# Cross-attention phase: per-tile context loads, one batch further ahead, with a re-spaced projection schedule

A Trainium2 kernel in raw Bass, reviewed for correctness before it was run.

## The reference

~~~python
import numpy as np
import jax
import jax.numpy as jnp
def _softmax(x, axis=-1):
    return jax.nn.softmax(x, axis=axis)
def _gelu(x):
    return jax.nn.gelu(x, approximate=True)
def _silu(x):
    return jax.nn.silu(x)
def _sigmoid(x):
    return jax.nn.sigmoid(x)
def _layernorm(x, axis=-1, eps=1e-05):
    m = jnp.mean(x, axis=axis, keepdims=True)
    v = jnp.var(x, axis=axis, keepdims=True)
    return (x - m) / jnp.sqrt(v + eps)
def _scatter_add(tgt, idx, src, axis=0):
    return tgt.at[idx].add(src)
def _segment_sum(src, seg, n):
    return jax.ops.segment_sum(src, seg, n)
kernel_name = 'mk_pixart_seq_d1_seqx_r2_87c654'
def setup_inputs(seed: int=0):
    np.random.seed(seed)
    _w = jnp.asarray
    def _rec_inputs():
        import jax
        import jax.numpy as jnp
        _rk = jax.random.key(seed)
        x = -0.0002928 + 1 * jax.random.normal(jax.random.fold_in(_rk, 1), (16, 224, 512), jnp.float32)
        _lenS = 224 - jax.random.randint(jax.random.fold_in(_rk, 7), (16,), 0, max(1, 224 // 4) + 1, jnp.int32)
        _lenS2 = 750 - jax.random.randint(jax.random.fold_in(_rk, 8), (16,), 0, max(1, 750 // 4) + 1, jnp.int32)
        cond_1024 = 0.0061147 + 1.02565 * jax.random.normal(jax.random.fold_in(_rk, 11), (16, 512), jnp.float32)
        _ctx_1024P = jax.random.normal(jax.random.fold_in(_rk, 12), (16, 16, 512), jnp.float32)
        _ctx_1024c = jax.random.dirichlet(jax.random.fold_in(_rk, 512), 0.3 * jnp.ones((16,), jnp.float32), (16, 750))
        _ctx_1024t = jnp.einsum('bsk,bkd->bsd', _ctx_1024c, _ctx_1024P)
        _ctx_1024t = _ctx_1024t * jax.lax.rsqrt(jnp.mean(jnp.square(_ctx_1024t)) + 1e-12) * 0.953939
        ctx_1024 = -0.00265004 + 0.998804 * (_ctx_1024t + 0.3 * jax.random.normal(jax.random.fold_in(_rk, 612), (16, 750, 512), jnp.float32))
        return (x, cond_1024, ctx_1024)
    x, cond_1024, ctx_1024 = _rec_inputs()
    def _L0_xcond_setup():
        import jax, jax.numpy as jnp
        import numpy as np
        LN_EPS = 1e-06
        def _ln(x):
            mu = jnp.mean(x, axis=-1, keepdims=True)
            var = jnp.var(x, axis=-1, keepdims=True)
            return (x - mu) * jax.lax.rsqrt(var + LN_EPS)
        key = jax.random.key(seed)
        H, NH = (512, 16)
        B, N, S = (4, 512, 77)
        MLP = int(H * 4.0)
        ks = jax.random.split(key, 20)
        s = 1.0 / np.sqrt(H)
        return {'x': jax.random.normal(ks[0], (B, N, H), jnp.float32), 'c': jax.random.normal(ks[1], (B, H), jnp.float32), 'context': jax.random.normal(ks[2], (B, S, H), jnp.float32), 'W_mod': jax.random.normal(ks[3], (H, 6 * H), jnp.float32) * s, 'b_mod': jnp.zeros((6 * H,), jnp.float32), 'W_qkv': jax.random.normal(ks[4], (H, 3 * H), jnp.float32) * s, 'b_qkv': jnp.zeros((3 * H,), jnp.float32), 'W_proj': jax.random.normal(ks[5], (H, H), jnp.float32) * s, 'b_proj': jnp.zeros((H,), jnp.float32), 'W_qc': jax.random.normal(ks[6], (H, H), jnp.float32) * s, 'b_qc': jnp.zeros((H,), jnp.float32), 'W_kvc': jax.random.normal(ks[7], (H, 2 * H), jnp.float32) * s, 'b_kvc': jnp.zeros((2 * H,), jnp.float32), 'W_cproj': jax.random.normal(ks[8], (H, H), jnp.float32) * s, 'b_cproj': jnp.zeros((H,), jnp.float32), 'W_mlp1': jax.random.normal(ks[9], (H, MLP), jnp.float32) * s, 'b_mlp1': jnp.zeros((MLP,), jnp.float32), 'W_mlp2': jax.random.normal(ks[10], (MLP, H), jnp.float32) * (1.0 / np.sqrt(MLP)), 'b_mlp2': jnp.zeros((H,), jnp.float32)}
    _L0_xcond_all = _L0_xcond_setup()
    _L0_xcond_in = {k: v for k, v in _L0_xcond_all.items() if k in ('W_mod', 'b_mod', 'W_qkv', 'b_qkv', 'W_proj', 'b_proj', 'W_qc', 'b_qc', 'W_kvc', 'b_kvc', 'W_cproj', 'b_cproj', 'W_mlp1', 'b_mlp1', 'W_mlp2', 'b_mlp2')}
    del _L0_xcond_all
    return {'x': x, 'cond_1024': cond_1024, 'ctx_1024': ctx_1024, 'L0_xcond_W_mod': _L0_xcond_in['W_mod'], 'L0_xcond_b_mod': _L0_xcond_in['b_mod'], 'L0_xcond_W_qkv': _L0_xcond_in['W_qkv'], 'L0_xcond_b_qkv': _L0_xcond_in['b_qkv'], 'L0_xcond_W_proj': _L0_xcond_in['W_proj'], 'L0_xcond_b_proj': _L0_xcond_in['b_proj'], 'L0_xcond_W_qc': _L0_xcond_in['W_qc'], 'L0_xcond_b_qc': _L0_xcond_in['b_qc'], 'L0_xcond_W_kvc': _L0_xcond_in['W_kvc'], 'L0_xcond_b_kvc': _L0_xcond_in['b_kvc'], 'L0_xcond_W_cproj': _L0_xcond_in['W_cproj'], 'L0_xcond_b_cproj': _L0_xcond_in['b_cproj'], 'L0_xcond_W_mlp1': _L0_xcond_in['W_mlp1'], 'L0_xcond_b_mlp1': _L0_xcond_in['b_mlp1'], 'L0_xcond_W_mlp2': _L0_xcond_in['W_mlp2'], 'L0_xcond_b_mlp2': _L0_xcond_in['b_mlp2']}
def reference(x, cond_1024, ctx_1024, L0_xcond_W_mod, L0_xcond_b_mod, L0_xcond_W_qkv, L0_xcond_b_qkv, L0_xcond_W_proj, L0_xcond_b_proj, L0_xcond_W_qc, L0_xcond_b_qc, L0_xcond_W_kvc, L0_xcond_b_kvc, L0_xcond_W_cproj, L0_xcond_b_cproj, L0_xcond_W_mlp1, L0_xcond_b_mlp1, L0_xcond_W_mlp2, L0_xcond_b_mlp2):
    import jax
    import jax.numpy as jnp
    def _L0_xcond_ref(x, c, context, W_mod, b_mod, W_qkv, b_qkv, W_proj, b_proj, W_qc, b_qc, W_kvc, b_kvc, W_cproj, b_cproj, W_mlp1, b_mlp1, W_mlp2, b_mlp2):
        import jax, jax.numpy as jnp
        import numpy as np
        LN_EPS = 1e-06
        def _ln(x):
            mu = jnp.mean(x, axis=-1, keepdims=True)
            var = jnp.var(x, axis=-1, keepdims=True)
            return (x - mu) * jax.lax.rsqrt(var + LN_EPS)
        B, N, H = x.shape
        NH = 16
        hd = H // NH
        scale = hd ** (-0.5)
        c_proj = jax.nn.silu(c) @ W_mod + b_mod
        shift_a, scale_a, gate_a, shift_m, scale_m, gate_m = jnp.split(c_proj, 6, axis=-1)
        def modulate(t, shift, sc):
            return t * (1 + sc[:, None]) + shift[:, None]
        x_norm = modulate(_ln(x), shift_a, scale_a)
        qkv = x_norm @ W_qkv + b_qkv
        q, k, v = jnp.split(qkv, 3, axis=-1)
        q = q.reshape(B, N, NH, hd).transpose(0, 2, 1, 3)
        k = k.reshape(B, N, NH, hd).transpose(0, 2, 1, 3)
        v = v.reshape(B, N, NH, hd).transpose(0, 2, 1, 3)
        attn_w = jax.nn.softmax(jnp.einsum('bhqd,bhkd->bhqk', q, k) * scale, axis=-1)
        attn_out = jnp.einsum('bhqk,bhkd->bhqd', attn_w, v)
        attn_out = attn_out.transpose(0, 2, 1, 3).reshape(B, N, H)
        attn_out = attn_out @ W_proj + b_proj
        x = x + gate_a[:, None] * attn_out
        S = context.shape[1]
        q_c = _ln(x) @ W_qc + b_qc
        kv_c = _ln(context) @ W_kvc + b_kvc
        k_c, v_c = jnp.split(kv_c, 2, axis=-1)
        q_c = q_c.reshape(B, N, NH, hd).transpose(0, 2, 1, 3)
        k_c = k_c.reshape(B, S, NH, hd).transpose(0, 2, 1, 3)
        v_c = v_c.reshape(B, S, NH, hd).transpose(0, 2, 1, 3)
        c_attn_w = jax.nn.softmax(jnp.einsum('bhqd,bhsd->bhqs', q_c, k_c) * scale, axis=-1)
        c_attn_out = jnp.einsum('bhqs,bhsd->bhqd', c_attn_w, v_c)
        c_attn_out = c_attn_out.transpose(0, 2, 1, 3).reshape(B, N, H)
        c_attn_out = c_attn_out @ W_cproj + b_cproj
        x = x + c_attn_out
        x_norm2 = modulate(_ln(x), shift_m, scale_m)
        h = jax.nn.gelu(x_norm2 @ W_mlp1 + b_mlp1)
        h = h @ W_mlp2 + b_mlp2
        x = x + gate_m[:, None] * h
        return x
    x = _L0_xcond_ref(x, cond_1024, ctx_1024, L0_xcond_W_mod, L0_xcond_b_mod, L0_xcond_W_qkv, L0_xcond_b_qkv, L0_xcond_W_proj, L0_xcond_b_proj, L0_xcond_W_qc, L0_xcond_b_qc, L0_xcond_W_kvc, L0_xcond_b_kvc, L0_xcond_W_cproj, L0_xcond_b_cproj, L0_xcond_W_mlp1, L0_xcond_b_mlp1, L0_xcond_W_mlp2, L0_xcond_b_mlp2)
    return x
_drawn_inputs = setup_inputs
def setup_inputs(seed=0):
    import zlib
    import numpy as np
    out = dict(_drawn_inputs(seed))
    spreads = {'L0_xcond_b_mod': (0.0, 0.1),
     'L0_xcond_b_qkv': (0.0, 0.1),
     'L0_xcond_b_proj': (0.0, 0.1),
     'L0_xcond_b_qc': (0.0, 0.571),
     'L0_xcond_b_kvc': (0.0, 0.1),
     'L0_xcond_b_cproj': (0.0, 0.1),
     'L0_xcond_b_mlp1': (0.0, 0.1),
     'L0_xcond_b_mlp2': (0.0, 0.1)}
    factors = {}
    for name, (base, spread) in spreads.items():
        noise = np.random.default_rng([zlib.crc32(name.encode()), seed]).standard_normal(out[name].shape)
        drawn = base * np.exp(spread * noise) if base else spread * noise
        out[name] = jnp.asarray(drawn.astype(out[name].dtype))
    for name, factor in factors.items():
        out[name] = (out[name] * factor).astype(out[name].dtype)
    return out
~~~

## The kernel before

This version passed the check below.

Parts that the change does not touch are left out, as marked.

~~~python
from contextlib import ExitStack
import concourse.bass as bass
from concourse import mybir
ALU = mybir.AluOpType
ACT = mybir.ActivationFunctionType
F32 = mybir.dt.float32
F32R = mybir.dt.float32r
AX_X = mybir.AxisListType.X
P = 128
B, N, H = 16, 224, 512
S = 750
NH, HD = 16, 32
MLP = 4 * H
KC = H // P
HPG = P // HD
QT, QN = 2, N // 2
ST, SN = 6, S // 6
SHALF = (4 * SN, 2 * SN)
TERMS = 3
SCALE = float(HD) ** -0.5
EPS = 1e-6
RING = 4
SHIFT_A, SCALE_A, GATE_A, SHIFT_M, SCALE_M, GATE_M = range(6)
class Batch:
# ... lines 25 to 27 left out
    def plus(self, d):
        return Batch(self.c + d, self.i)
    def index(self):
        return self.i * 2 + self.c
    def n(self, per, k):
        return self.i * (2 * per) + (self.c * per + k)
    def pair(self, per, k=0):
        return self.i * per + ((self.c // 2) * per + k)
def wait(eng, sem, value):
    if not (isinstance(value, int) and value <= 0):
        eng.wait_ge(sem, value)
def product(pe, out, lhs, rhs, first, last):
    pe.matmul(out, lhs[0], rhs[1], start=first, stop=False)
    pe.matmul(out, lhs[1], rhs[0], start=False, stop=False)
    return pe.matmul(out, lhs[0], rhs[0], start=False, stop=last)
def alloc(nc, ctx, phase):
    def sb(name, shape, dt=F32):
        return ctx.enter_context(nc.sbuf_tensor(f"{phase}_{name}", shape, dt))
    def ps(name, shape=(P, 512)):
        return ctx.enter_context(nc.psum_tensor(f"{phase}_{name}", list(shape), F32))
    sems = []
    def sem(name):
        sems.append(nc.alloc_semaphore(f"{phase}_{name}"))
# ... lines 51 to 76 left out
def condition_phase(nc, cond_t, w_mod, b_mod, gates, mod_t, ident, parts, columns):
    NM = 6 * H
    with ExitStack() as ctx:
# ... lines 80 to 95 left out
        ORDER = [SHIFT_A, SCALE_A, SHIFT_M, SCALE_M, GATE_A, GATE_M]
# ... lines 97 to 102 left out
        def _(sp):
            sp.dma_start(c_in[:], cond_t).then_inc(cond_in, 16)
            sp.dma_start(bm[:], b_mod.rearrange("(a n) -> a n", a=1).broadcast_to([B, NM])).then_inc(bm_in, 16)
            for t, (src, st, _, _, _) in enumerate(views):
                wait(sp, low_done, t - RING + 1)
                sp.dma_start(st, src).then_inc(w_in[t % RING], 16)
            for dst, src in columns:
                sp.dma_start(dst, src).then_inc(columns_in, 16)
            for m in ORDER:
                sp.dma_start(wm[:, m], w_mod[:, m * H:(m + 1) * H].rearrange("(k p) n -> p k n", p=P)).then_inc(wm_in[m], 16)
# ... lines 113 to 118 left out
        def _(act):
            act.wait_ge(cond_in, 16)
            act.activation(c_exp[:], c_in[:], ACT.Exp, scale=-1.0).then_inc(exp_done, 1)
            for t, (_, st, hi, _, f) in enumerate(views):
                act.wait_ge(w_in[t % RING], 16 * (t // RING + 1))
                act.activation(hi, st, ACT.Identity, scale=f).then_inc(high_done, 1)
        @block.vector
        def _(dve):
# ... lines 127 to 130 left out
            dve.wait_ge(inv_done, 1)
            dve.tensor_tensor(c_silu[:], c_in[:], c_inv[:], ALU.mult).then_inc(silu_done, 1)
            for t, (_, st, hi, lo, f) in enumerate(views):
                dve.wait_ge(high_done, t + 1)
# ... lines 135 to 167 left out
def load_phase(nc, phase, parts, columns):
    with ExitStack() as ctx:
# ... lines 170 to 176 left out
        def _(sp):
            for t, (src, st, _, _, _) in enumerate(views):
                wait(sp, low_done, t - RING + 1)
                sp.dma_start(st, src).then_inc(w_in[t % RING], 16)
            for dst, src in columns:
                sp.dma_start(dst, src).then_inc(columns_in, 16)
            sp.wait_ge(columns_in, 16 * len(columns))
        @block.scalar
# ... lines 185 to 194 left out
def self_phase(nc, x, cond_t, w_mod, b_mod, w_qkv, b_qkv_t, w_proj, b_proj, w_qc, b_qc_t, gates, x1, qc, mod_t, ident, select, neg_half, eps):
    with ExitStack() as ctx:
# ... lines 197 to 260 left out
        STACK = 16 * HPG * TERMS
        block = ctx.enter_context(nc.Block())
        def bodies(eng, body):
            body(Batch(0), True, True, False, False)
            body(Batch(1), True, True, True, False)
# ... lines 266 to 270 left out
            body(Batch(B), False, False, True, True)
        def far(b):
            return not (isinstance(b.i, int) and b.c > B - 3)
        FILL = [[("tx1", 1, 0), ("c", 0, 0), ("c", 0, 1)], [("c", 1, 0)], [("c", 1, 1)], [("k", 0, 0), ("k", 0, 1)],
# ... lines 275 to 281 left out
        def _(sp):
            def load_x(b):
                wait(sp, xT_ps, b.n(2, 0))
                sp.dma_start(x_in[:], x[bass.ds(b.index(), 1)].rearrange("a (t p) n -> p (a t) n", p=QN)).then_inc(x_loaded, 16)
            def stack(b, low_done, src, dst, sems, terms):
                sp.wait_ge(low_done, b.n(2, 2))
                for j in range(HPG):
                    for r in range(TERMS):
                        sp.dma_start(dst[HD * r:HD * r + HD, b.par, j].bitcast(F32),
                                     src[terms[r]][HD * j:HD * j + HD].bitcast(F32)).then_inc(sems[b.par], 16)
            def load_res(b):
                wait(sp, yT_ps, b.n(2, 0))
                sp.dma_start(x_res[:], x[bass.ds(b.index(), 1)].rearrange("a (t p) n -> p (a t) n", p=QN)).then_inc(res_loaded, 16)
                wait(sp, gated, b.n(2, 0))
                sp.dma_start(gate[:], gates[0, bass.ds(b.index(), 1)].broadcast_to([QN, H])).then_inc(gate_loaded, 16)
            def store_x1(b):
                for t in range(QT):
                    sp.wait_ge(summed, b.n(2, t + 1))
                    sp.dma_start(x1[bass.ds(b.index(), 1), t * QN:(t + 1) * QN].rearrange("a p n -> p (a n)"), y[:, t]).then_inc(x1_out, 16)
            def store_qc(b):
                sp.wait_ge(c_l, b.n(2, 2))
                for s in range(2):
                    sp.dma_start(qc[bass.ds(b.index(), 1), s].rearrange("a (g p) n -> p (a g) n", p=P), natq[s][:].bitcast(F32)).then_inc(qc_out, 16)
            def body(b, att, nxt, prv, old):
                a, z = b.plus(1), b.plus(-1)
# ... lines 307 to 326 left out
        def _(pe):
            def trans(src, c, ready, b, done):
                pe.wait_ge(ready, b.n(2, 2))
                for k in range(2):
# ... lines 331 to 333 left out
                last.then_inc(done, 1)
            def channels(c, m, w, first_chunk, src, done):
                at = (first_chunk + m) * P
                for k in range(KC):
                    last = product(pe, pj_ps[c][:, m * N:(m + 1) * N], (w[0][:, k, at:at + P], w[1][:, k, at:at + P]),
                                   (src[0][:, k], src[1][:, k]), k == 0, k == KC - 1)
                if m == 1:
                    last.then_inc(done, 1)
            def tokens(t, part, w, at, src, done):
                for k in range(2 * part, 2 * part + 2):
                    last = product(pe, pj_ps[t][0:QN, :], tuple(s[:, k, t * QN:(t + 1) * QN] for s in src),
                                   (w[0][:, k, at:at + H], w[1][:, k, at:at + H]), k == 0, k == KC - 1)
                if part == 1:
                    last.then_inc(done, 1)
            def score(b, h):
# ... lines 349 to 353 left out
                for t in range(QT):
                    last = pe.matmul(sc_ps[h % 2][0:QN, t * N:(t + 1) * N], qst[:, b.par, j, g, t * QN:(t + 1) * QN],
                                     kst[:, b.par, j, g, :], start=True, stop=True)
                last.then_inc(scored, 1)
            def trans_p(b, h):
# ... lines 359 to 380 left out
            def spread(b, g):
                pe.wait_ge(rT_done, b.n(KC, g + 1))
                pe.matmul(or_ps[:, R0:R0 + N], select[:], rT[:], start=True, stop=True).then_inc(rb_ps, 1)
            def fill(kind, c, part, o, b, att, nxt, prv, old):
                a, z, y2 = b.plus(1), b.plus(-1), b.plus(-2)
# ... lines 386 to 482 left out
        def _(dve):
            def stats(b, src, ready, value, st, mv, s_stats, s_mv):
                for t in range(QT):
                    wait(dve, ready, value(t))
                    last = dve.bn_stats(st[:, t], src[:, t])
                last.then_inc(s_stats, 1)
                dve.wait_ge(s_stats, b.n(1, 1))
# ... lines 490 to 496 left out
            def modulate(b, c):
# ... lines 498 to 500 left out
                for k in range(2):
                    m = 2 * c + k
                    last = dve.tensor_scalar(xv[:, m], tx_ps[:, k * N:(k + 1) * N], mod_t[:, KC + m, bass.ds(b.index(), 1)],
                                             mod_t[:, m, bass.ds(b.index(), 1)], ALU.mult, ALU.add)
                last.then_inc(xT_v, 1)
            def lows(b, c, high, low, bias, first_chunk, dst=nat):
# ... lines 507 to 525 left out
            def row_max(b, h):
                dve.wait_ge(scored, b.n(NH, h + 1))
                wait(dve, exped, b.n(NH, h - 1))
                dve.tensor_reduce(nmax[:, h % 2], sc_ps[h % 2][0:QN, 0:QT * N].rearrange("p (t k) -> p t k", t=QT), AX_X, ALU.max,
                                  negate=True).then_inc(maxed, 1)
            def copy_p(b, h):
                dve.wait_ge(pT_ps, b.n(NH, h + 1))
# ... lines 533 to 545 left out
            def body(b, att, nxt, prv, old):
                a, z, far_b = b.plus(1), b.plus(-1), b.plus(2)
                for h in range(NH):
# ... lines 549 to 578 left out
                    if prv and h == 4:
                        low_o(z, 0)
                        low_o(z, 1)
                    if far(b) and h == 6:
                        stats(far_b, x_in, x_loaded, lambda t: far_b.n(16, 0), st1, mv1, stats1, mvs1)
                    if far(b) and h == 8:
                        neg_mean(far_b, mv1, rs1, nm1, rstd1, nmr1)
                    if prv and h == 10:
# ... lines 587 to 609 left out
        def _(act):
            def apply_ln(b, t, src, dst, rs, nm, s_nmr, s_out):
                act.wait_ge(s_nmr, b.n(1, 1))
                act.activation(dst[:, t], src[:, t], ACT.Identity, bias=nm[:, t:t + 1], scale=rs[:, t:t + 1]).then_inc(s_out, 1)
            def high_x(b):
                act.wait_ge(xT_v, b.n(2, 2))
# ... lines 616 to 653 left out
            def body(b, att, nxt, prv, old):
                a, z = b.plus(1), b.plus(-1)
                for h in range(NH):
# ... lines 657 to 664 left out
                    for kind, c, part, o in fills(b, h, nxt, prv, old):
# ... lines 666 to 677 left out
                        if kind == "c" and part == 1:
                            if c == 0 and att:
                                act.wait_ge(q_stacked[b.par], b.pair(STACK, STACK))
                            if c == 0 and not att:
                                act.wait_ge(qc_out, o.n(32, 0))
                            highs(o, c, c_ps, c_h, bqcs, 2 * c, natq)
# ... lines 684 to 691 left out
                    if prv and h == 3:
                        highs_o(z, 0)
                        highs_o(z, 1)
                    if far(b) and h in (9, 10):
                        apply_ln(b.plus(2), h - 9, x_in, x_in, rs1, nm1, nmr1, xhat1)
                    for t in range(QT) if prv and h == 11 else ():
# ... lines 698 to 717 left out
        def _(pool):
# ... lines 719 to 734 left out
            def body(b, att, nxt, prv, old):
                a, z = b.plus(1), b.plus(-1)
                if nxt:
                    low_x(a)
                if far(b):
                    rstd(b.plus(2), mv1, ve1, rs1, mvs1, vareps1, rstd1)
                if prv:
# ... lines 742 to 749 left out
def cross_phase(nc, ctx_in_dram, w_kvc, b_kvc_t, qc, o_dram, ident, neg_half, eps):
    with ExitStack() as ctx:
        sb, ps, sem = alloc(nc, ctx, "cross")
        ROWS = TERMS * HD + 2
        wkv = [sb(f"wkv_{s}", [P, KC, 2 * H], F32R) for s in "hl"]
        bkv = sb("bkv", [P, 2 * KC])
        c_in = sb("c_in", [SN, ST, H])
        load_phase(nc, "cross", [(w_kvc, wkv[0], wkv[1], 1.0)],
                   [(bkv[:], b_kvc_t), (c_in[:], ctx_in_dram[0].rearrange("(t p) n -> p t n", p=SN))])
        kst = sb("kst", [ROWS, KC, HPG, S], F32R)
        qst = sb("qst", [ROWS, KC, HPG, N], F32R)
        nat = [sb(f"nat_{s}", [P, KC, S], F32R) for s in "hl"]
        cT = [sb(f"cT_{s}", [P, KC, S], F32R) for s in "hl"]
        vt = sb("vt", [SN, 2, ST, H])
        prT = sb("prT", [SN, HPG + 1, ST, N])
        ou = sb("ou", [P, 2, N])
        part = sb("part", [SN, 2, N])
        psum = sb("psum", [SN, HPG + 1, N])
        ones = sb("ones", [SN, HD])
        nmax = sb("nmax", [QN, 2, QT, HPG])
        nsplit = sb("nsplit", [QN, 2, QT, 2, HPG], F32R)
        mrow = sb("mrow", [2 * HPG, N], F32R)
        rb = sb("rb", [P, N])
        st = sb("st", [SN, ST, 6])
        turn = sb("turn", [1, 1])
        mv = sb("mv", [SN, ST, 2])
        ve, rs, nm = sb("ve", [SN, ST]), sb("rs", [SN, ST]), sb("nm", [SN, ST])
        sc_ps = [ps(f"sc_ps{i}", (P, 1024)) for i in range(QT)]
        tr_ps = [ps(f"tr_ps{i}") for i in range(2)]
        pj_ps = ps("pj_ps")
        or_ps = ps("or_ps")
        SC0 = 512 - SHALF[0]
        R0 = 256
        M0 = 768
        c_loaded, stats_done, mvs, vareps, rstd, nmr, chat = (sem(s) for s in ("c_loaded", "stats_done", "mvs", "vareps", "rstd", "nmr", "chat"))
        cT_ps, cT_h, cT_l = sem("cT_ps"), sem("cT_h"), sem("cT_l")
        k_ps, k_h, k_l = sem("k_ps"), sem("k_h"), sem("k_l")
        v_ps, v_done = sem("v_ps"), sem("v_done")
        k_stacked = [sem(f"k_stacked{g}") for g in range(KC)]
        q_stacked = [sem(f"q_stacked{g}") for g in range(KC)]
        scored_t = [sem(f"scored_t{t}") for t in range(QT)]
        maxed, m_ps, m_h, m_l, m_row, m_in = (sem(s) for s in ("maxed", "m_ps", "m_h", "m_l", "m_row", "m_in"))
        st_ps, exped, pre_summed, p_summed, constant = (sem(s) for s in ("st_ps", "exped", "pre_summed", "p_summed", "constant"))
        pv_done, sum_ps, inverted, o_done = (sem(s) for s in ("pv_done", "sum_ps", "inverted", "o_done"))
        o_out = [sem(f"o_out{i}") for i in range(2)]
        STACK, QSTACK = 16 * HPG * TERMS, 16 * TERMS
        HALVES = ((0, SHALF[0]), (SHALF[0], SHALF[1]))
        KHALVES = ((0, 376), (376, S - 376))
        FILL = [[("k", 0, 0)], [("k", 0, 1)], [], [("k", 1, 0)], [("k", 1, 1)],
                [("k", 2, 0)], [], [("k", 2, 1)], [("k", 3, 0)], [("k", 3, 1)],
                [("v", 0), ("c", 0)], [("v", 1), ("c", 1)], [("v", 2), ("c", 2)],
                [("v", 3), ("c", 3)], [("v", 4), ("c", 4)], [("v", 5), ("c", 5)]]
        ORDER = [f for step in FILL for f in step if f[0] != "c"]
        LAG = 6
        block = ctx.enter_context(nc.Block())
        def bodies(eng, body):
            body(Batch(0), True, True, False)
            body(Batch(1), True, True, True)
            with eng.Fori(0, (B - 4) // 2) as i:
                body(Batch(2, i), True, True, True)
                body(Batch(3, i), True, True, True)
            body(Batch(B - 2), True, True, True)
            body(Batch(B - 1), True, False, True)
            body(Batch(B), False, False, True)
        def far(b):
            return not (isinstance(b.i, int) and b.c > B - 3)
        def exists(b, kind):
            at = 2 if not isinstance(b.i, int) else b.c
            return {"k": at < B - 1, "v": at < B - 1, "c": at < B - 2}[kind]
        OF = {"k": 1, "v": 1, "c": 2}
        def fill_at(b, h, kinds):
            return [(f, b) for f in FILL[h] if f[0] in kinds and exists(b, f[0])]
        def bank_free(b, fill):
            before = [(b.plus(-1), f) for f in ORDER if exists(b.plus(-1) if isinstance(b.i, int) else b, f[0])]
            before += [(b, f) for f in ORDER[:ORDER.index(fill)] if exists(b, f[0])]
            o, (kind, *where) = before[-1]
            o = o.plus(OF[kind])
            if kind == "k":
                return k_l, o.n(2 * KC, 2 * where[0] + where[1] + 1)
            return v_done, o.n(ST, where[0] + 1)
        STEP = {f[1]: h for h, step in enumerate(FILL) for f in step if f[0] == "c"}
        def t_scores(b):
            return not isinstance(b.i, int) or b.c >= 0
        def tile_at(h):
            return [f[1] for f in FILL[h % NH] if f[0] == "c"]
        def bank(h, c):
            return tr_ps[(3 * h + c + sum(len(tile_at(i)) for i in range(h))) % 2]
        def late(b, h, att, prv):
            if h >= LAG:
                return [(b, h - LAG)] if att else []
            return [(b.plus(-1), h - LAG + NH)] if prv else []
        def slot(h):
            return HPG if h % (2 * HPG) == HPG else h % HPG
        def late_group(b, h, att, prv):
            if h % HPG != (LAG + HPG) % HPG:
                return []
            g = (h - LAG - HPG) // HPG
            if g >= 0:
                return [(b, g)] if att else []
            return [(b.plus(-1), g + KC)] if prv else []
        @block.sync
        def _(sp):
            def load_c(b):
                wait(sp, cT_ps, b.n(ST, 0))
                sp.dma_start(c_in[:], ctx_in_dram[bass.ds(b.index(), 1)].rearrange("a (t p) n -> p (a t) n", p=SN)).then_inc(c_loaded, 16)
            def load_q(b, g):
                wait(sp, st_ps, b.n(3 * NH, 3 * HPG * (g + 1) - 3 * NH))
                for r, s in enumerate((0, 0, 1)):
                    src = qc[bass.ds(b.index(), 1), s, g * P:(g + 1) * P].rearrange("a (j d) t -> d (a j) t", d=HD)
                    sp.dma_start(qst[HD * r:HD * r + HD, g].bitcast(F32), src).then_inc(q_stacked[g], 16)
            def stack_k(b, g):
                sp.wait_ge(k_l, b.n(2 * KC, 2 * g + 2))
                wait(sp, st_ps, b.n(3 * NH, 3 * HPG * (g + 1) - 3 * NH))
                for j in range(HPG):
                    for r, s in enumerate((0, 1, 0)):
                        sp.dma_start(kst[HD * r:HD * r + HD, g, j].bitcast(F32),
                                     nat[s][HD * j:HD * j + HD, g].bitcast(F32)).then_inc(k_stacked[g], 16)
            def place_maxima(b, g):
                sp.wait_ge(m_row, b.n(QT * KC, QT * (g + 1)))
                sp.dma_start(qst[TERMS * HD:ROWS, g].bitcast(F32), mrow[:].bitcast(F32)).then_inc(m_in, 16)
            def body(b, att, nxt, prv):
                a = b.plus(1)
                if far(b):
                    load_c(b.plus(2))
                for g in (2, 3, 0, 1):
                    o = b if g >= 2 else a
                    if (att and not first(b)) if g >= 2 else nxt:
                        load_q(o, g)
                        stack_k(o, g)
                    if att:
                        place_maxima(b, (g + 2) % KC)
            def first(b):
                return isinstance(b.i, int) and b.c == 0
            load_c(Batch(1))
            for g in range(KC):
                load_q(Batch(0), g)
            for g in range(KC):
                stack_k(Batch(0), g)
            bodies(sp, body)
        @block.tensor
        def _(pe):
            def fill_(body_b, fill):
                if fill[0] != "c":
                    wait(pe, *bank_free(body_b, fill))
                kind, *where = fill
                b = body_b.plus(OF[kind])
                if kind == "c":
                    t, = where
                    pe.wait_ge(chat, b.n(ST, t + 1))
                    wait(pe, cT_l, b.n(ST, t))
                    if t_scores(body_b):
                        pe.wait_ge(exped, body_b.n(3 * NH, 3 * (STEP[t] - LAG) + 2))
                    for k in range(KC):
                        last = pe.transpose(tr_ps[1][:, k * SN:(k + 1) * SN], c_in[:, t, k * P:(k + 1) * P], ident[0:SN, 0:SN])
                    last.then_inc(cT_ps, 1)
                if kind == "k":
                    g, half = where
                    pe.wait_ge(cT_l, b.n(ST, ST if half else 4))
                    c0, cn = KHALVES[half]
                    for k in range(KC):
                        last = product(pe, pj_ps[:, 0:cn], tuple(w[:, k, g * P:(g + 1) * P] for w in wkv),
                                       tuple(c[:, k, c0:c0 + cn] for c in cT), k == 0, k == KC - 1)
                    last.then_inc(k_ps, 1)
                if kind == "v":
                    t, = where
                    pe.wait_ge(cT_l, b.n(ST, t + 1))
                    for k in range(KC):
                        last = product(pe, pj_ps[0:SN, :], tuple(c[:, k, t * SN:(t + 1) * SN] for c in cT),
                                       tuple(w[:, k, H:2 * H] for w in wkv), k == 0, k == KC - 1)
                    last.then_inc(v_ps, 1)
            def turn_maxima(b, g, t):
                if t == 0:
                    pe.wait_ge(m_l, b.n(KC, g + 1))
                pe.wait_ge(maxed, b.n(NH * QT, (HPG * g + HPG - 1) * QT + t + 1))
                pe.transpose(sc_ps[t][0:2 * HPG, M0:M0 + QN], nsplit[:, g % 2, t].rearrange("p s j -> p (s j)").bitcast(F32),
                             ident[0:QN, 0:QN]).then_inc(m_ps, 1)
            def score(b, h, t):
                g, j = h // HPG, h % HPG
                if j == 0 and t == 0:
# ... lines 929 to 933 left out
                for c0, cn in HALVES:
                    last = pe.matmul(sc_ps[t][0:QN, SC0 + c0:SC0 + c0 + cn], qst[0:TERMS * HD, g, j, t * QN:(t + 1) * QN],
                                     kst[0:TERMS * HD, g, j, c0:c0 + cn], start=True, stop=True)
                last.then_inc(scored_t[t], 1)
            def score_t(body_b, b, h, c):
# ... lines 939 to 944 left out
                prev = body_b.plus(-1) if step == 0 else body_b
                if before and c == 1 and (not isinstance(prev.i, int) or exists(prev, "c")):
                    pe.wait_ge(cT_l, prev.plus(OF["c"]).n(ST, before[0] + 1))
                for m in range(2):
                    kt = 2 * c + m
                    last = pe.matmul(bank(step, c)[0:SN, m * N:(m + 1) * N], kst[:, g, j, kt * SN:(kt + 1) * SN],
                                     qst[:, g, j, :], start=True, stop=True)
                last.then_inc(st_ps, 1)
            def pv(b, g):
# ... lines 954 to 959 left out
                        h = g * HPG + j
                        last = pe.matmul(or_ps[HD * j:HD * j + HD, 0:N], vt[:, b.par, kt, h * HD:h * HD + HD],
                                         prT[:, slot(h), kt], start=kt == 0, stop=kt == ST - 1)
                last.then_inc(pv_done, 1)
            def sums(b, g):
                pe.wait_ge(p_summed, b.n(NH, HPG * (g + 1)))
                for j in range(HPG):
                    last = pe.matmul(or_ps[HD * j:HD * j + HD, R0:R0 + N], ones[:], psum[:, slot(g * HPG + j)],
                                     start=True, stop=True)
                last.then_inc(sum_ps, 1)
            def body(b, att, nxt, prv):
                a = b.plus(1)
                for h in range(NH):
                    for c in range(ST // 2):
                        for f, o in fill_at(b, h, "kv") if c == 1 else ():
                            fill_(o, f)
                        for o, l in late(b, h, att, prv):
                            score_t(b, o, l, c)
                        if c > 0 and h % HPG == HPG - 1 and att:
                            turn_maxima(b, h // HPG, c - 1)
                        if c > 0 and h < NH - 1 and att:
                            score(b, h + 1, c - 1)
                        if c > 0 and h == NH - 1 and nxt:
                            score(a, 0, c - 1)
                    for o, g in late_group(b, h, att, prv):
                        pv(o, g)
                    for o, g in late_group(b, h - 1, att, prv):
                        sums(o, g)
                    for f, o in fill_at(b, h, "c"):
                        fill_(o, f)
            pe.wait_ge(constant, 2)
            for t in range(ST):
                fill_(Batch(-2), ("c", t))
            for h in range(NH):
                for f, o in fill_at(Batch(-1), h, "kvc"):
                    fill_(o, f)
            for t in range(QT):
                score(Batch(0), 0, t)
            bodies(pe, body)
        @block.vector
        def _(dve):
            def stats(b, t):
                if t == 0:
                    wait(dve, c_loaded, b.n(16, 0))
                dve.bn_stats(st[:, t], c_in[:, t]).then_inc(stats_done, 1)
            def aggregate(b, half):
                at = range(3 * half, 3 * half + 3)
                dve.wait_ge(stats_done, b.n(ST, 3 * half + 3))
                dve.memset(turn[:], 0.0)
                for t in at:
                    last = dve.bn_aggr(mv[:, t], st[:, t])
                last.then_inc(mvs, 1)
            def neg_mean(b, half):
                dve.wait_ge(rstd, b.n(2, half + 1))
                at = slice(3 * half, 3 * half + 3)
                dve.scalar_tensor_tensor(out=nm[:, at], in0=mv[:, at, 0], scalar=-1.0, in1=rs[:, at], op0=ALU.mult, op1=ALU.mult).then_inc(nmr, 1)
            def low(b, fill):
                kind, *where = fill
                b = b.plus(OF[kind])
                if kind == "c":
                    t, = where
                    dve.wait_ge(cT_h, b.n(ST, t + 1))
                    at = slice(t * SN, (t + 1) * SN)
                    dve.tensor_tensor(cT[1][:, :, at], tr_ps[1][:, 0:KC * SN].rearrange("p (k n) -> p k n", k=KC),
                                      cT[0][:, :, at].bitcast(F32), ALU.subtract).then_inc(cT_l, 1)
                if kind == "k":
                    g, half = where
                    c0, cn = KHALVES[half]
                    dve.wait_ge(k_h, b.n(2 * KC, 2 * g + half + 1))
                    dve.scalar_tensor_tensor(out=nat[1][:, g, c0:c0 + cn], in0=pj_ps[:, 0:cn], scalar=bkv[:, g:g + 1],
                                             in1=nat[0][:, g, c0:c0 + cn].bitcast(F32), op0=ALU.add, op1=ALU.subtract).then_inc(k_l, 1)
                if kind == "v":
                    t, = where
                    dve.wait_ge(v_ps, b.n(ST, t + 1))
                    wait(dve, pv_done, b.n(KC, -KC))
                    dve.tensor_copy(vt[:, b.par, t], pj_ps[0:SN, :]).then_inc(v_done, 1)
            def row_max(b, h, t):
                g, j = h // HPG, h % HPG
                dve.wait_ge(scored_t[t], b.n(NH, h + 1))
                dve.tensor_reduce(nmax[:, g % 2, t, j:j + 1], sc_ps[t][0:QN, SC0:SC0 + S], AX_X, ALU.max, negate=True).then_inc(maxed, 1)
            def split_maxima(b, g):
                dve.wait_ge(maxed, b.n(NH * QT, QT * HPG * (g + 1)))
                wait(dve, m_ps, b.n(QT * KC, QT * (g - 1)))
                dve.tensor_copy(nsplit[:, g % 2, :, 0], nmax[:, g % 2]).then_inc(m_h, 1)
                dve.wait_ge(m_h, b.n(KC, g + 1))
                dve.tensor_tensor(nsplit[:, g % 2, :, 1], nmax[:, g % 2], nsplit[:, g % 2, :, 0].bitcast(F32),
# ... lines 1046 to 1059 left out
            def body(b, att, nxt, prv):
                a = b.plus(1)
                for h in range(NH):
# ... lines 1063 to 1075 left out
                    if h % HPG == HPG - 2 and att:
                        split_maxima(b, h // HPG)
                    if far(b) and 2 <= h < 2 + ST:
                        stats(b.plus(2), h - 2)
                    if far(b) and h in (5, 8):
                        aggregate(b.plus(2), (h - 5) // 3)
                    if far(b) and h in (7, 10):
                        neg_mean(b.plus(2), (h - 7) // 3)
            def norm(b):
# ... lines 1085 to 1103 left out
        def _(act):
            def apply_ln(b, t):
                if t % 3 == 0:
                    act.wait_ge(nmr, b.n(2, t // 3 + 1))
                act.activation(c_in[:, t], c_in[:, t], ACT.Identity, bias=nm[:, t:t + 1], scale=rs[:, t:t + 1]).then_inc(chat, 1)
            def high(b, fill):
                kind, *where = fill
                b = b.plus(OF[kind])
                if kind == "c":
                    t, = where
                    act.wait_ge(cT_ps, b.n(ST, t + 1))
                    wait(act, v_ps, b.n(ST, t + 1 - ST))
                    wait(act, k_ps, b.n(2 * KC, 0 if t >= 4 else -1))
                    act.copy(cT[0][:, :, t * SN:(t + 1) * SN], tr_ps[1][:, 0:KC * SN].rearrange("p (k n) -> p k n", k=KC)).then_inc(cT_h, 1)
                if kind == "k":
                    g, half = where
# ... lines 1120 to 1124 left out
            def exps(b, h, c):
                act.wait_ge(st_ps, b.n(3 * NH, 3 * h + c + 1))
                if c == 0:
                    g, j = h // HPG, h % HPG
                    wait(act, p_summed, b.n(NH, h - (HPG if j else 2 * HPG) + 1))
                    wait(act, pv_done, b.n(KC, g if j else g - 1))
                act.activation(prT[:, slot(h), 2 * c:2 * c + 2], bank((h + LAG) % NH, c)[0:SN, 0:2 * N].rearrange("p (k t) -> p k t", k=2),
                               ACT.Exp).then_inc(exped, 1)
            def body(b, att, nxt, prv):
                for h in range(NH):
# ... lines 1135 to 1139 left out
                    for f, o in fill_at(b, h, "c"):
                        high(o, f)
                    if far(b) and 8 <= h < 8 + ST:
                        apply_ln(b.plus(2), h - 8)
            for t in range(ST):
# ... lines 1145 to 1154 left out
        def _(pool):
            def inverse_std(b, half):
                at = slice(3 * half, 3 * half + 3)
                pool.wait_ge(mvs, b.n(2, half + 1))
                pool.tensor_tensor(ve[:, at], mv[:, at, 1], eps[0:SN, 0:3], ALU.add).then_inc(vareps, 1)
                pool.wait_ge(vareps, b.n(2, half + 1))
                pool.tensor_tensor(rs[:, at], ve[:, at], neg_half[0:SN, 0:3], ALU.pow).then_inc(rstd, 1)
            def store(b, g):
                pool.wait_ge(o_done, b.n(KC, g + 1))
                pool.dma_start(o_dram[g * P:(g + 1) * P, bass.ds(b.index(), 1)].rearrange("p a t -> p (a t)"), ou[:, g % 2]).then_inc(o_out[g % 2], 16)
            def sum_p(b, h):
                g, j = h // HPG, slot(h)
# ... lines 1167 to 1174 left out
            def body(b, att, nxt, prv):
                for h in range(NH):
                    for o, g in late_group(b, h - 3, att, prv):
                        store(o, g)
                    if far(b) and h in (6, 9):
                        inverse_std(b.plus(2), (h - 6) // 3)
                    for o, l in late(b, h, att, prv):
# ... lines 1182 to 1188 left out
def mlp_phase(nc, x1, o_dram, b_vc_t, w_cproj, b_cproj, w_mlp1, b_mlp1_t, w_mlp2, b_mlp2, gates, out, mod_t, ident, neg_half, eps):
    MC = MLP // P
    TILES = B * N // P
    GT = 4
    GROUPS = TILES // GT
    GN = GT * P
    GR = 3
    LAG = 2
    ring = 4
    with ExitStack() as ctx:
# ... lines 1199 to 1261 left out
        SPLIT_AT = {4: 0, 7: 1, 9: 2, 11: 3}
        RESIDUAL_AT = {5: 0, 8: 1, 10: 2, 12: 3}
        NORM_AT = {6: 0, 9: 1, 11: 2, 13: 3}
        TURN_AT = {7: 0, 10: 1, 12: 2, 14: 3}
# ... lines 1266 to 1330 left out
        def _(pe):
# ... lines 1332 to 1375 left out
            for n in range(GROUPS):
                for c in range(MC):
                    q = n * MC + c
                    hidden(q)
                    due_turn, due_residual = ahead(n, c, TURN_AT), ahead(n, c, RESIDUAL_AT)
                    if due_turn is not None:
                        trans_x(due_turn)
                    if due_residual is not None:
                        cproj(due_residual)
                    if c == 0 and n > 0:
# ... lines 1386 to 1556 left out
def build(nc, x, context, cond_t, w_mod, b_mod, w_qkv, b_qkv_t, w_proj, b_proj, w_qc, b_qc_t, w_kvc, b_kvc_t,
          w_cproj, b_cproj, w_mlp1, b_mlp1_t, w_mlp2, b_mlp2, out):
    x1 = nc.dram_tensor("x1", (B, N, H), F32, kind="Internal").ap()
    qc = nc.dram_tensor("qc", (B, 2, H, N), F32, kind="Internal").ap()
    o_cross = nc.dram_tensor("o_cross", (H, B, N), F32, kind="Internal").ap()
    gates = nc.dram_tensor("gates", (2, B, H), F32, kind="Internal").ap()
# ... lines 1563 to 1573 left out
def kernel(x, cond_1024, ctx_1024, **weights):
# ... lines 1575 to 1589 left out
    aps = {name[3:]: nc.dram_tensor(name, a.shape, F32, kind="ExternalInput").ap() for name, a in arrays.items()}
    out = nc.dram_tensor("out", (B, N, H), F32, kind="ExternalOutput").ap()
# ... lines 1592 to 1595 left out
~~~

## The change

The context batch used to arrive in one DMA that could start only after the last transpose of the batch before it. The load is now cut into six tiles, each issued as soon as its own slot of `c_in` has been transposed, and it runs for batch b+3 during body b, so the statistics find their data early. The `FILL` table packs the key projections into steps 0 to 7 and spreads the value projections over the later steps. The loop gives up one trip and two bodies are peeled, so that the last bodies can leave out the loads that no longer exist.

~~~diff
--- before.py
+++ after.py
@@ -794,21 +794,23 @@
         o_out = [sem(f"o_out{i}") for i in range(2)]
         STACK, QSTACK = 16 * HPG * TERMS, 16 * TERMS
         HALVES = ((0, SHALF[0]), (SHALF[0], SHALF[1]))
         KHALVES = ((0, 376), (376, S - 376))
-        FILL = [[("k", 0, 0)], [("k", 0, 1)], [], [("k", 1, 0)], [("k", 1, 1)],
-                [("k", 2, 0)], [], [("k", 2, 1)], [("k", 3, 0)], [("k", 3, 1)],
-                [("v", 0), ("c", 0)], [("v", 1), ("c", 1)], [("v", 2), ("c", 2)],
-                [("v", 3), ("c", 3)], [("v", 4), ("c", 4)], [("v", 5), ("c", 5)]]
+        FILL = [[("k", 0, 0)], [("k", 0, 1)], [("k", 1, 0)], [("k", 1, 1)],
+                [("k", 2, 0)], [("k", 2, 1)], [("k", 3, 0)], [("k", 3, 1)],
+                [("v", 0)], [("v", 1)], [("c", 0)], [("v", 2), ("c", 1)], [("v", 3), ("c", 2)],
+                [("v", 4), ("c", 3)], [("c", 4)], [("v", 5), ("c", 5)]]
         ORDER = [f for step in FILL for f in step if f[0] != "c"]
         LAG = 6
         block = ctx.enter_context(nc.Block())
         def bodies(eng, body):
             body(Batch(0), True, True, False)
             body(Batch(1), True, True, True)
-            with eng.Fori(0, (B - 4) // 2) as i:
+            with eng.Fori(0, (B - 6) // 2) as i:
                 body(Batch(2, i), True, True, True)
                 body(Batch(3, i), True, True, True)
+            body(Batch(B - 4), True, True, True)
+            body(Batch(B - 3), True, True, True)
             body(Batch(B - 2), True, True, True)
             body(Batch(B - 1), True, False, True)
             body(Batch(B), False, False, True)
         def far(b):
@@ -848,11 +850,14 @@
                 return [(b, g)] if att else []
             return [(b.plus(-1), g + KC)] if prv else []
         @block.sync
         def _(sp):
-            def load_c(b):
-                wait(sp, cT_ps, b.n(ST, 0))
-                sp.dma_start(c_in[:], ctx_in_dram[bass.ds(b.index(), 1)].rearrange("a (t p) n -> p (a t) n", p=SN)).then_inc(c_loaded, 16)
+            def load_c(b, t):
+                wait(sp, cT_ps, b.n(ST, t + 1 - ST))
+                src = ctx_in_dram[bass.ds(b.index(), 1), t * SN:(t + 1) * SN].rearrange("a p n -> (a p) n")
+                sp.dma_start(c_in[:, t], src).then_inc(c_loaded, 16)
+            def more(b):
+                return not (isinstance(b.i, int) and b.c > B - 4)
             def load_q(b, g):
                 wait(sp, st_ps, b.n(3 * NH, 3 * HPG * (g + 1) - 3 * NH))
                 for r, s in enumerate((0, 0, 1)):
                     src = qc[bass.ds(b.index(), 1), s, g * P:(g + 1) * P].rearrange("a (j d) t -> d (a j) t", d=HD)
@@ -868,22 +873,27 @@
                 sp.wait_ge(m_row, b.n(QT * KC, QT * (g + 1)))
                 sp.dma_start(qst[TERMS * HD:ROWS, g].bitcast(F32), mrow[:].bitcast(F32)).then_inc(m_in, 16)
             def body(b, att, nxt, prv):
                 a = b.plus(1)
-                if far(b):
-                    load_c(b.plus(2))
                 for g in (2, 3, 0, 1):
                     o = b if g >= 2 else a
                     if (att and not first(b)) if g >= 2 else nxt:
                         load_q(o, g)
                         stack_k(o, g)
+                    for t in {0: (), 1: (3, 4), 2: (), 3: ()}[g] if more(b) else ():
+                        load_c(b.plus(3), t)
                     if att:
                         place_maxima(b, (g + 2) % KC)
+                    for t in {0: (0, 1, 2), 1: (5,), 2: (), 3: ()}[g] if more(b) else ():
+                        load_c(b.plus(3), t)
             def first(b):
                 return isinstance(b.i, int) and b.c == 0
-            load_c(Batch(1))
+            for t in range(ST):
+                load_c(Batch(1), t)
             for g in range(KC):
                 load_q(Batch(0), g)
+            for t in range(ST):
+                load_c(Batch(2), t)
             for g in range(KC):
                 stack_k(Batch(0), g)
             bodies(sp, body)
         @block.tensor
@@ -998,10 +1008,9 @@
             bodies(pe, body)
         @block.vector
         def _(dve):
             def stats(b, t):
-                if t == 0:
-                    wait(dve, c_loaded, b.n(16, 0))
+                wait(dve, c_loaded, b.n(16 * ST, 16 * (t + 1 - ST)))
                 dve.bn_stats(st[:, t], c_in[:, t]).then_inc(stats_done, 1)
             def aggregate(b, half):
                 at = range(3 * half, 3 * half + 3)
                 dve.wait_ge(stats_done, b.n(ST, 3 * half + 3))
~~~

## The check

The check is the build for the chip, then a run in the instruction-level simulator with its race detector on. The run must end, and the outputs must be finite and agree with the reference within bounds. The ways it can end:

A. it passes
B. a data race: two accesses to the same memory (SBUF, PSUM or DRAM) that nothing orders, a PSUM bank conflict among them
C. a semaphore race: a wait that different increments can meet, or an increment or clear that is not ordered with a wait and can change what the wait sees
D. deadlock or hang: instructions wait on each other for ever, whether the build finds the cycle, the simulator stops, or the run times out
E. NaN or inf turns up in an output or on the way
F. wrong values: finite, but they differ from the reference by more than the check allows
G. a read of memory that was never written or still holds another tile's data, or an access out of bounds
H. the build refuses the kernel: no space, an operand or instruction that the hardware rules do not allow, or a check of the builder such as low-precision accumulation
I. the chip stops the program with an error

## The review, before the run

**Trip counts.** `Fori(0, (B - 6) // 2)` makes 5 trips, batches 2 to 11. Peeled bodies 12 to 16 follow, so none is lost or doubled. `more(b)` holds through body 12, which loads batch 15. Batch 0 comes from `load_phase`, and batches 1 and 2 from the SP preamble. Safe.

**FILL.** The table still has 16 steps. Tiles `c` 0 to 5 stay at steps 10 to 15, so `STEP` and `bank()` are unchanged. `ORDER` is the same sequence, so `bank_free` gives the same values.
- `v` t still precedes `c` t (v2 at 11, c2 at 12; v5 and c5 both at 15, v first), which `wait(act, v_ps, ...)` needs.
- v0 moves to step 8. Its `pv_done` wait needs the previous batch's last `pv`, issued at step 6. Safe.
- Keys of group 3 now start at step 6. Stacking the old ones needs `st_ps` from step 5 and `place_maxima(b, 0)`. Both lie earlier, so this can stall but shows no cycle.

**SP order.** Loads 0 to 2 wait for transposes of steps 10 to 12, after `place_maxima(b, 2)`, which step 14 needs. Loads 3 and 4 wait for steps 13 and 14, before `place_maxima(b, 3)`, which is needed only at step 2 of the next body. Load 5 waits for step 15. In the preamble, the batch 2 loads wait for batch 1 transposes, which need no `stack_k(Batch(0), g)`. No deadlock found.

**Reuse of `c_in[:, t]`.** The wait `b.n(ST, t + 1 - ST)` on `cT_ps` is exactly the previous batch's transpose of tile t. That transpose follows `apply_ln`, which follows `bn_stats`. The write-after-read side is ordered.

**Shapes.** `c_in[:, t]` is [125, 512], and the source slice gives (a p) = 125 by 512 with a = 1. Fine.

**`c_loaded`, the place that deserves the least trust.** All six loads do `.then_inc(c_loaded, 16)` on one semaphore. The reader takes intermediate values: `wait(dve, c_loaded, b.n(16 * ST, 16 * (t + 1 - ST)))`, which for batch 1 is 16, 32, ... 96.

The arithmetic is right only if no load adds to the count before the one before it has landed. Nothing ensures that. The SP waits between loads are on `cT_ps` of the batch before, never on completion of the previous load.

For batch 1, once the batch 0 transposes are through, all six DMAs can be in flight. `stats(Batch(1), 0)` at 16 can then be met by a mixture of the loads' increments, with tile 0 still missing.

The Trainium skill's DMA page says that completion is not FIFO per issuing engine, and that two DMAs in flight on one semaphore can pass an intermediate wait early. By its rule, 125 partitions use k = 5 engines, so each HWDGE load posts 16 − 5 = 11 at once. Two issued loads give 22, already above 16, with no data landed.

The old code had one DMA per batch on `c_loaded`. The next waited for all transposes of the batch before, so only one was ever in flight. Elsewhere in the shown code the pattern is avoided: `w_in[t % RING]`, `wm_in[m]`, `k_stacked[g]`, `q_stacked[g]` and `o_out[g % 2]` each have one semaphore per slot or group, and `columns_in` is awaited only at its total. The steady state has the same fault: loads 0 to 5 of batch b+3 are all issued before body b+1 waits on their partial counts.

A race detector should object at the first such wait, in the DVE preamble for batch 1. The same fault might be named as a data race between the DMA write and `bn_stats`. Six semaphores, one per tile, would close it.

**Numerics.** The arithmetic is unchanged.

Chances: A 0.13, B 0.07, C 0.70, D 0.05, E 0.01, F 0.01, G 0.01, H 0.01, I 0.01.
Forecast: C

## The result

The version failed with a semaphore race.

~~~text
SemaphoreRace: DVE (I-12520) waits for semaphore $100 cross_c_loaded >= 16, which can be met by SP (I-5898) (incremented it to 16) and also by SP (I-5908) (incremented it to 96): on hardware the wait may pass after either.
~~~

## The repair

A later version passed the same check. Against the failing version:

~~~diff
--- before.py
+++ after.py
@@ -775,19 +775,20 @@
         mv = sb("mv", [SN, ST, 2])
         ve, rs, nm = sb("ve", [SN, ST]), sb("rs", [SN, ST]), sb("nm", [SN, ST])
         sc_ps = [ps(f"sc_ps{i}", (P, 1024)) for i in range(QT)]
         tr_ps = [ps(f"tr_ps{i}") for i in range(2)]
         pj_ps = ps("pj_ps")
         or_ps = ps("or_ps")
         SC0 = 512 - SHALF[0]
         R0 = 256
         M0 = 768
-        c_loaded, stats_done, mvs, vareps, rstd, nmr, chat = (sem(s) for s in ("c_loaded", "stats_done", "mvs", "vareps", "rstd", "nmr", "chat"))
+        c_loaded = [sem(f"c_loaded{t}") for t in range(ST)]
+        stats_done, mvs, vareps, rstd, nmr, chat = (sem(s) for s in ("stats_done", "mvs", "vareps", "rstd", "nmr", "chat"))
         cT_ps, cT_h, cT_l = sem("cT_ps"), sem("cT_h"), sem("cT_l")
         k_ps, k_h, k_l = sem("k_ps"), sem("k_h"), sem("k_l")
         v_ps, v_done = sem("v_ps"), sem("v_done")
         k_stacked = [sem(f"k_stacked{g}") for g in range(KC)]
         q_stacked = [sem(f"q_stacked{g}") for g in range(KC)]
         scored_t = [sem(f"scored_t{t}") for t in range(QT)]
         maxed, m_ps, m_h, m_l, m_row, m_in = (sem(s) for s in ("maxed", "m_ps", "m_h", "m_l", "m_row", "m_in"))
         st_ps, exped, pre_summed, p_summed, constant = (sem(s) for s in ("st_ps", "exped", "pre_summed", "p_summed", "constant"))
         pv_done, sum_ps, inverted, o_done = (sem(s) for s in ("pv_done", "sum_ps", "inverted", "o_done"))
@@ -848,19 +849,19 @@
             g = (h - LAG - HPG) // HPG
             if g >= 0:
                 return [(b, g)] if att else []
             return [(b.plus(-1), g + KC)] if prv else []
         @block.sync
         def _(sp):
             def load_c(b, t):
                 wait(sp, cT_ps, b.n(ST, t + 1 - ST))
                 src = ctx_in_dram[bass.ds(b.index(), 1), t * SN:(t + 1) * SN].rearrange("a p n -> (a p) n")
-                sp.dma_start(c_in[:, t], src).then_inc(c_loaded, 16)
+                sp.dma_start(c_in[:, t], src).then_inc(c_loaded[t], 16)
             def more(b):
                 return not (isinstance(b.i, int) and b.c > B - 4)
             def load_q(b, g):
                 wait(sp, st_ps, b.n(3 * NH, 3 * HPG * (g + 1) - 3 * NH))
                 for r, s in enumerate((0, 0, 1)):
                     src = qc[bass.ds(b.index(), 1), s, g * P:(g + 1) * P].rearrange("a (j d) t -> d (a j) t", d=HD)
                     sp.dma_start(qst[HD * r:HD * r + HD, g].bitcast(F32), src).then_inc(q_stacked[g], 16)
             def stack_k(b, g):
                 sp.wait_ge(k_l, b.n(2 * KC, 2 * g + 2))
@@ -1003,19 +1004,19 @@
             for h in range(NH):
                 for f, o in fill_at(Batch(-1), h, "kvc"):
                     fill_(o, f)
             for t in range(QT):
                 score(Batch(0), 0, t)
             bodies(pe, body)
         @block.vector
         def _(dve):
             def stats(b, t):
-                wait(dve, c_loaded, b.n(16 * ST, 16 * (t + 1 - ST)))
+                wait(dve, c_loaded[t], b.n(16, 0))
                 dve.bn_stats(st[:, t], c_in[:, t]).then_inc(stats_done, 1)
             def aggregate(b, half):
                 at = range(3 * half, 3 * half + 3)
                 dve.wait_ge(stats_done, b.n(ST, 3 * half + 3))
                 dve.memset(turn[:], 0.0)
                 for t in at:
                     last = dve.bn_aggr(mv[:, t], st[:, t])
                 last.then_inc(mvs, 1)
             def neg_mean(b, half):
~~~

## Why

**The fault.** All six tile loads of a batch raise one semaphore: `sp.dma_start(c_in[:, t], src).then_inc(c_loaded, 16)`. The reader waits for partial sums of it: `wait(dve, c_loaded, b.n(16 * ST, 16 * (t + 1 - ST)))`. A partial sum says how many increments have arrived, not which tiles have landed.

**The numbers.** With `ST` = 6, batch 1 gives 96 + 16 * (t − 5), which is 16, 32, 48, 64, 80 and 96 for tiles 0 to 5. For batch 0 the value is never above 0, so `wait` emits nothing. The value 16 in the message is therefore the wait of batch 1, tile 0.

The message names two SP increments that can meet it, one to 16 and one to 96. These are the first and the sixth increment of 16. They fit the loads of tiles 0 and 5 in `load_c(Batch(1), t)`, which SP issues in that order.

**Why nothing orders them.** In SP's preamble each load waits only on `wait(sp, cT_ps, b.n(ST, t + 1 - ST))`. For batch 1 that is `cT_ps` at 1 to 6, the transposes of batch 0. PE makes those in its own preamble with `fill_(Batch(-2), ("c", t))`. That chain needs batch 0's data, not the completion of any batch 1 load.

SP can therefore issue tile 5's load while tile 0's is still in flight. Increments of the later loads can raise the count past 16 before tile 0 has landed. `bn_stats` on `c_in[:, 0]` would then read before its data arrived.

The old version had one DMA per batch on `c_loaded`. The next load waited for every transpose of the batch before, so only one was in flight and the total was the only value awaited.

**The repair.** Three edits act together:
- `c_loaded = [sem(f"c_loaded{t}") for t in range(ST)]` makes one semaphore per tile slot.
- `.then_inc(c_loaded[t], 16)` lets only tile t's loads raise it.
- `wait(dve, c_loaded[t], b.n(16, 0))` asks for 16 per batch: 16 for batch 1, 32 for batch 2.

This is a cure. Two loads of one slot are never in flight together. The next load of tile t waits for the previous batch's transpose of tile t, which waits for `chat`. That goes back through `nmr`, `rstd`, `mvs` and `stats_done` to the `bn_stats` that waited on `c_loaded[t]`. Each wait now has one possible last increment.

The other line of that hunk only keeps the remaining six names allocated.

The new `FILL` table, the shorter `Fori` with two more peeled bodies, `more(b)` and the placement of the loads are the same in the version that passed. They are not the cause.

**Not settled.** The message gives one wait and two of its possible increments. No run shows whether the waits for later tiles, or those inside the loop, would also have been reported. Keeping one semaphore and waiting for the batch total before every tile should also be sound, because no load of the next batch can be issued before the first of these waits has passed. It would give up the early start per tile (not run).

## On a chip

Yes, it could do harm: the Trainium skill's DMA page says that completion is not FIFO per issuing engine, that an HWDGE load on k engines posts 16 − k increments at once, and that two loads in flight on one semaphore were measured to pass a wait early with stale data. By its rule 125 partitions give k = 5, so two issued loads could show 22 against a wait for 16 with nothing landed, and `bn_stats` could read the slot's previous contents and give wrong statistics. No run on a chip is shown.

## The review in hindsight

The forecast was right, and so was the place: "A race detector should object at the first such wait, in the DVE preamble for batch 1." The deciding step was to compare what the SP waits order with what the reader needs: "The SP waits between loads are on `cT_ps` of the batch before, never on completion of the previous load." Working out the first awaited value as 16 matched the message.

One sentence claims too much: "loads 0 to 5 of batch b+3 are all issued before body b+1 waits on their partial counts" is stated as fact, but nothing shown orders SP's issue of load 5 against DVE's first wait in the next body. It is enough for the fault that two of the loads can be in flight at once. Whether the detector would also object inside the loop was not run.

## What to carry to other kernels

When one DMA is cut into several, check every wait on its semaphore. A wait for the total of the pieces can stay sound, but a wait for a partial sum assumes that a later piece adds nothing to the count before an earlier one has landed, and the DMA page says that it can.
For each pair of DMAs on one semaphore, look for a line that makes the second wait until a reader has waited for the first. If there is none and anything short of the total is awaited, give each slot that can be in flight its own semaphore, and check that a slot's next load cannot be issued before its last one was awaited.
